# A change to a kernel

A Trainium2 kernel in raw Bass. Each change is traced through the code before it is run; then its result is given, and at the end why.

## The kernel

This version passes the check below.

~~~python
from contextlib import ExitStack
import concourse.bass as bass
from concourse import mybir
F32 = mybir.dt.float32
I32 = mybir.dt.int32
ALU = mybir.AluOpType
ACT = mybir.ActivationFunctionType
P = 128
FIELDS = 32
QUADS = P // FIELDS
BATCH = 512
DIM = 256
CHUNKS = DIM // P
GROUPS = BATCH // QUADS
PAIRS = GROUPS // 2
RING = 32
OCTET = 8
OCTETS = GROUPS // OCTET
OCTET_PAIRS = OCTET // 2
OCTET_COLS = OCTET * QUADS
BLOCK_OCTETS = ((0, 4), (4, 8), (8, 11), (11, 14), (14, 16))
BLOCKS = len(BLOCK_OCTETS)
WIDEST = 4 * OCTET_COLS
SLOTS = FIELDS // QUADS
H1 = 512
H2 = 256
N1 = H1 // P
N2 = H2 // P
DENSE = 16
def tower_kernel(nc, ids, tables, dense, w1, w2, vectors, y):
    with ExitStack() as ctx:
        def sb(name, shape, dt=F32):
            return ctx.enter_context(nc.sbuf_tensor(name, shape, dt))
        def psum(name, shape):
            return ctx.enter_context(nc.psum_tensor(name, shape, F32))
        def sem(name):
            return ctx.enter_context(nc.semaphore(name))
        ids_sb = sb("ids_sb", [P, GROUPS + 1], I32)
        idx = sb("idx", [P, GROUPS], I32)
        ident = sb("ident", [P, P])
        rows = sb("rows", [P, RING, DIM])
        xt = sb("xt", [P, 2, 2, DIM])
        z = sb("z", [P, SLOTS, BATCH])
        w1_sb = sb("w1_sb", [P, SLOTS, H1])
        w2_sb = sb("w2_sb", [P, N1, H2])
        vec_sb = sb("vec_sb", [P, N1 + 2 * N2])
        h1 = sb("h1", [P, N1, WIDEST])
        h2 = sb("h2", [P, N2, WIDEST])
        y_row = sb("y_row", [1, BATCH])
        b1 = vec_sb[:, 0:N1]
        b2 = vec_sb[:, N1:N1 + N2]
        w3 = vec_sb[:, N1 + N2:N1 + 2 * N2]
        xt_ps = psum("xt_ps", [P, 2, 2, DIM])
        gram_ps = psum("gram_ps", [P, 2, OCTET, P])
        act_ps = psum("act_ps", [P, 4, WIDEST])
        dve_ps = psum("dve_ps", [P, 4, WIDEST])
        h1_ps = [act_ps[:, 0, :], dve_ps[:, 0, :], act_ps[:, 1, :], dve_ps[:, 1, :]]
        h2_ps = [act_ps[:, 2, :], dve_ps[:, 2, :]]
        y_ps = act_ps[0:1, 3, :]
        ids_loaded = sem("ids_loaded")
        dense_loaded = sem("dense_loaded")
        w1_loaded = sem("w1_loaded")
        w2_loaded = sem("w2_loaded")
        vec_loaded = sem("vec_loaded")
        idx_ready = sem("idx_ready")
        ident_zeroed = sem("ident_zeroed")
        ident_ready = sem("ident_ready")
        rows_landed = [sem(f"rows_landed_{n}") for n in range(RING)]
        transposed = sem("transposed")
        xt_dve = sem("xt_dve")
        xt_act = sem("xt_act")
        gram_done = sem("gram_done")
        z_dve = sem("z_dve")
        z_act = sem("z_act")
        h1_done = sem("h1_done")
        h1_act = sem("h1_act")
        h1_dve = sem("h1_dve")
        h2_done = sem("h2_done")
        h2_act = sem("h2_act")
        h2_dve = sem("h2_dve")
        y_done = sem("y_done")
        y_copied = sem("y_copied")
        y_stored = sem("y_stored")
        z_by_quad = z[:].rearrange("p s (g q) -> p q g s", q=QUADS)
        def copy_dots(copy, quads, first, count):
            o, at = first // OCTET, first % OCTET
            for q in quads:
                for jq in range(QUADS):
                    lo = 1 if jq == 0 else 0
                    j0 = FIELDS * q + SLOTS * jq
                    last = copy(
                        z_by_quad[FIELDS * jq:FIELDS * (jq + 1), q, first:first + count, lo:SLOTS],
                        gram_ps[FIELDS * q:FIELDS * (q + 1), o % 2, at:at + count, j0 + lo:j0 + SLOTS])
            return last
        def block_cols(b):
            lo, hi = BLOCK_OCTETS[b]
            return OCTET_COLS * lo, OCTET_COLS * (hi - lo)
        def block_of_pair(stage_pair):
            for b in range(BLOCKS - 1):
                if stage_pair == OCTET_PAIRS * BLOCK_OCTETS[b][1] + 1:
                    return b
            return None
        block = ctx.enter_context(nc.Block())
        @block.sync
        def _(sp):
            sp.dma_start(ids_sb[:], ids).then_inc(ids_loaded, 16)
            sp.wait_ge(transposed, 2)
            sp.dma_start(z[0:FIELDS, 0, :], dense).then_inc(dense_loaded, 16)
            for n in range(SLOTS):
                sp.wait_ge(transposed, n + 3)
                sp.dma_start(w1_sb[:, n, :], w1[:, n, :]).then_inc(w1_loaded, 16)
            sp.wait_ge(transposed, SLOTS + 3)
            sp.dma_start(w2_sb[:], w2.rearrange("(k p) n -> p k n", p=P)).then_inc(w2_loaded, 16)
            sp.wait_ge(y_copied, BLOCKS)
            sp.dma_start(y.rearrange("b o -> o b"), y_row[:]).then_inc(y_stored, 16)
            sp.wait_ge(y_stored, 16)
        @block.gpsimd
        def _(pool):
            nc.gpsimd.memset(ident[:], 0.0).then_inc(ident_zeroed, 1)
            pool.wait_ge(ident_zeroed, 1)
            nc.gpsimd.affine_select(out=ident[:], in_=ident[:], compare_op=ALU.not_equal, fill=1.0,
                                    base=0, pattern=[[-1, P]], channel_multiplier=1).then_inc(ident_ready, 1)
            pool.wait_ge(idx_ready, 1)
            for g in range(GROUPS):
                if g == OCTET:
                    pool.wait_ge(idx_ready, 2)
                if g >= RING:
                    pool.wait_ge(transposed, g - RING + 1)
                pool.indirect_dma_start(rows[:, g % RING, :], None, tables,
                                        bass.IndirectOffsetOnAxis(idx[:, g:g + 1], 0)
                                        ).then_inc(rows_landed[g % RING], 16)
        @block.tensor
        def _(pe):
            def transpose_group(g, bank, place):
                pe.wait_ge(rows_landed[g % RING], 16 * (g // RING + 1))
                for k in range(CHUNKS):
                    last = nc.tensor.transpose(xt_ps[:, bank, place, P * k:P * (k + 1)],
                                               rows[:, g % RING, P * k:P * (k + 1)], ident[:])
                last.then_inc(transposed, 1)
            def gram_group(g, bank, place):
                for k in range(CHUNKS):
                    x = xt[:, bank, place, P * k:P * (k + 1)]
                    last = nc.tensor.matmul(gram_ps[:, g // OCTET % 2, g % OCTET, :], x, x,
                                            start=(k == 0), stop=(k == CHUNKS - 1))
                return last
            def transpose_pair(pair):
                for place in range(2):
                    transpose_group(2 * pair + place, pair % 2, place)
            def gram_pair(pair):
                octet = pair // OCTET_PAIRS
                if pair % OCTET_PAIRS == 0 and octet >= 2:
                    pe.wait_ge(z_dve, octet - 1)
                    pe.wait_ge(z_act, octet - 1)
                pe.wait_ge(xt_act if pair % 2 else xt_dve, pair // 2 + 1)
                gram_group(2 * pair, pair % 2, 0)
                gram_group(2 * pair + 1, pair % 2, 1).then_inc(gram_done, 1)
            def h1_part(b, features):
                col, n = block_cols(b)
                for m in features:
                    if m >= 2:
                        pe.wait_ge(h1_dve if m % 2 else h1_act, 2 * b + 1)
                    elif m == 0 and b:
                        pe.wait_ge(y_copied, b)
                    for s in range(SLOTS):
                        last = nc.tensor.matmul(h1_ps[m][:, 0:n], w1_sb[:, s, P * m:P * (m + 1)],
                                                z[:, s, col:col + n],
                                                start=(s == 0), stop=(s == SLOTS - 1))
                    last.then_inc(h1_done, 1)
            def h1_first(b):
                pe.wait_ge(z_dve, BLOCK_OCTETS[b][1])
                pe.wait_ge(z_act, BLOCK_OCTETS[b][1])
                if b == 0:
                    pe.wait_ge(dense_loaded, 16)
                    pe.wait_ge(w1_loaded, 16 * SLOTS)
                h1_part(b, (0, 1))
            def h2_all(b):
                _, n = block_cols(b)
                if b == 0:
                    pe.wait_ge(w2_loaded, 16)
                pe.wait_ge(h1_act, 2 * b + 2)
                for m in range(N2):
                    for k in range(N1):
                        if m == 0 and k == N1 - 1:
                            pe.wait_ge(h1_dve, 2 * b + 2)
                        last = nc.tensor.matmul(h2_ps[m][:, 0:n], w2_sb[:, k, P * m:P * (m + 1)],
                                                h1[:, k, 0:n], start=(k == 0), stop=(k == N1 - 1))
                    last.then_inc(h2_done, 1)
            def y_all(b):
                _, n = block_cols(b)
                if b == 0:
                    pe.wait_ge(vec_loaded, 16)
                for m in range(N2):
                    pe.wait_ge(h2_dve if m else h2_act, b + 1)
                    last = nc.tensor.matmul(y_ps[:, 0:n], w3[:, m:m + 1], h2[:, m, 0:n],
                                            start=(m == 0), stop=(m == N2 - 1))
                last.then_inc(y_done, 1)
            def mlp_at(pair):
                for stage, ahead in ((h1_first, 0), (lambda b: h1_part(b, (2, 3)), 1), (h2_all, 3), (y_all, 4)):
                    b = block_of_pair(pair - ahead)
                    if b is not None:
                        stage(b)
            pe.wait_ge(ident_ready, 1)
            transpose_pair(0)
            for pair in range(1, PAIRS - 1):
                transpose_pair(pair)
                gram_pair(pair - 1)
                mlp_at(pair)
            pair = PAIRS - 1
            transpose_group(2 * pair, 1, 0)
            gram_pair(pair - 1)
            transpose_group(2 * pair + 1, 0, 0)
            pe.wait_ge(xt_act, PAIRS // 2)
            gram_group(2 * pair, 1, 0)
            pe.wait_ge(xt_dve, PAIRS // 2 + 1)
            gram_group(2 * pair + 1, 0, 0).then_inc(gram_done, 1)
            h1_first(BLOCKS - 1)
            h1_part(BLOCKS - 1, (2, 3))
            h2_all(BLOCKS - 1)
            y_all(BLOCKS - 1)
        @block.vector
        def _(dve):
            dve.wait_ge(ids_loaded, 16)
            for lo, hi in ((0, OCTET), (OCTET, GROUPS)):
                nc.vector.tensor_tensor(idx[:, lo:hi], ids_sb[:, lo:hi],
                                        ids_sb[:, GROUPS:GROUPS + 1].to_broadcast([P, hi - lo]),
                                        ALU.add).then_inc(idx_ready, 1)
            def copy_pair(pair):
                dve.wait_ge(transposed, 2 * pair + 2)
                nc.vector.tensor_copy(xt[:, 0], xt_ps[:, 0]).then_inc(xt_dve, 1)
            def dots(first, count):
                dve.wait_ge(gram_done, (first + count) // 2)
                return copy_dots(nc.vector.tensor_copy, (0, 1), first, count)
            def h1_relu(b):
                _, n = block_cols(b)
                for m in (1, 3):
                    dve.wait_ge(h1_done, N1 * b + m + 1)
                    nc.vector.tensor_scalar(h1[:, m, 0:n], h1_ps[m][:, 0:n], b1[:, m:m + 1], 0.0,
                                            ALU.add, ALU.max).then_inc(h1_dve, 1)
            def h2_relu(b):
                _, n = block_cols(b)
                dve.wait_ge(h2_done, N2 * b + 2)
                nc.vector.tensor_scalar(h2[:, 1, 0:n], h2_ps[1][:, 0:n], b2[:, 1:2], 0.0,
                                        ALU.add, ALU.max).then_inc(h2_dve, 1)
            def y_copy(b):
                col, n = block_cols(b)
                dve.wait_ge(y_done, b + 1)
                nc.vector.tensor_copy(y_row[:, col:col + n], y_ps[:, 0:n]).then_inc(y_copied, 1)
            def mlp_at(pair):
                for stage, ahead in ((h1_relu, 1), (h2_relu, 3), (y_copy, 5)):
                    b = block_of_pair(pair - ahead)
                    if b is not None:
                        if stage == h1_relu and b == 0:
                            dve.wait_ge(vec_loaded, 16)
                        stage(b)
            for pair in range(0, PAIRS, 2):
                copy_pair(pair)
                if pair and pair % OCTET_PAIRS == 0:
                    dots(2 * pair - OCTET, OCTET).then_inc(z_dve, 1)
                mlp_at(pair)
            dots(GROUPS - OCTET, OCTET // 2)
            dve.wait_ge(transposed, GROUPS)
            nc.vector.tensor_copy(xt[:, 0, 0], xt_ps[:, 0, 0]).then_inc(xt_dve, 1)
            dots(GROUPS - OCTET // 2, OCTET // 2).then_inc(z_dve, 1)
            h1_relu(BLOCKS - 1)
            h2_relu(BLOCKS - 1)
            y_copy(BLOCKS - 1)
        @block.scalar
        def _(act):
            act.dma_start(vec_sb[:], vectors).then_inc(vec_loaded, 16)
            def copy_pair(pair):
                act.wait_ge(transposed, 2 * pair + 2)
                nc.scalar.copy(xt[:, 1], xt_ps[:, 1]).then_inc(xt_act, 1)
            def dots(first, count):
                act.wait_ge(gram_done, (first + count) // 2)
                return copy_dots(nc.scalar.copy, (2, 3), first, count)
            def h1_relu(b):
                _, n = block_cols(b)
                for m in (0, 2):
                    act.wait_ge(h1_done, N1 * b + m + 1)
                    nc.scalar.activation(h1[:, m, 0:n], h1_ps[m][:, 0:n], ACT.Relu,
                                         bias=b1[:, m:m + 1]).then_inc(h1_act, 1)
            def h2_relu(b):
                _, n = block_cols(b)
                act.wait_ge(h2_done, N2 * b + 1)
                nc.scalar.activation(h2[:, 0, 0:n], h2_ps[0][:, 0:n], ACT.Relu,
                                     bias=b2[:, 0:1]).then_inc(h2_act, 1)
            def mlp_at(pair):
                for stage, ahead in ((h1_relu, 0), (h2_relu, 2)):
                    b = block_of_pair(pair - ahead)
                    if b is not None:
                        if stage == h1_relu and b == 0:
                            act.wait_ge(vec_loaded, 16)
                        stage(b)
            for pair in range(1, PAIRS - 1, 2):
                copy_pair(pair)
                if pair % OCTET_PAIRS == OCTET_PAIRS - 1:
                    octet = pair // OCTET_PAIRS
                    dots(OCTET * octet, OCTET).then_inc(z_act, 1)
                mlp_at(pair)
            dots(GROUPS - OCTET, OCTET // 2)
            act.wait_ge(transposed, GROUPS - 1)
            nc.scalar.copy(xt[:, 1, 0], xt_ps[:, 1, 0]).then_inc(xt_act, 1)
            dots(GROUPS - OCTET // 2, OCTET // 2).then_inc(z_act, 1)
            h1_relu(BLOCKS - 1)
            h2_relu(BLOCKS - 1)
def interaction_weights(w_top1):
    import numpy as np
    out = np.zeros((QUADS, FIELDS, SLOTS, w_top1.shape[1]), w_top1.dtype)
    i, j = np.triu_indices(FIELDS, k=1)
    out[j // SLOTS, i, j % SLOTS] = w_top1[:len(i)]
    out[0, :DENSE, 0] = w_top1[len(i):]
    return out.reshape(P, SLOTS, -1)
def kernel(**inputs):
    import numpy as np
    import concourse.bacc as bacc
    from concourse.bass_utils import run_bass_kernel_spmd
    a = {name: np.asarray(x) for name, x in inputs.items()}
    tables = [a[f"tbl_{f}"] for f in range(FIELDS)]
    starts = np.cumsum([0] + [len(t) for t in tables[:-1]]).astype(np.int32)
    ids = a["ids"].reshape(GROUPS, QUADS, FIELDS).transpose(1, 2, 0).reshape(P, GROUPS)
    dense = np.zeros((FIELDS, BATCH), a["dense_ctx"].dtype)
    dense[:DENSE] = a["dense_ctx"].T
    arrays = {
        "ids": np.concatenate([ids, np.tile(starts, QUADS).reshape(P, 1)], axis=1),
        "tables": np.concatenate(tables, axis=0),
        "dense": dense,
        "w1": interaction_weights(a["W_top1"]),
        "w2": np.ascontiguousarray(a["W_top2"]),
        "vectors": np.ascontiguousarray(np.concatenate(
            [a[n].reshape(-1, P) for n in ("b_top1", "b_top2", "W_top3")], axis=0).T),
    }
    nc = bacc.Bacc("TRN2", target_bir_lowering=False, num_devices=1)
    args = [nc.dram_tensor(name, x.shape, mybir.dt.from_np(x.dtype), kind="ExternalInput").ap()
            for name, x in arrays.items()]
    y = nc.dram_tensor("y", (BATCH, 1), F32, kind="ExternalOutput").ap()
    tower_kernel(nc, *args, y)
    run = run_bass_kernel_spmd(nc, [arrays], core_ids=[0])
    return run.results[0]["y"]
~~~

## The check

Each version is built for the chip and then run in the instruction-level simulator with its race detector on. The run must end, and the outputs must be finite and agree with the reference within bounds. A version can fail by a data race, a semaphore race, a deadlock, NaN or inf, wrong values, a read of memory that it has not written, or a refusal by the build. The simulator fills memory that was never written with NaN and refuses most reads of bytes that still belong to an earlier tile.

## Change 1, to the kernel above

~~~diff
--- before.py
+++ after.py
@@ -13,21 +13,35 @@
 CHUNKS = DIM // P
 GROUPS = BATCH // QUADS
 PAIRS = GROUPS // 2
-RING = 32
+RING = 16
 OCTET = 8
 OCTETS = GROUPS // OCTET
 OCTET_PAIRS = OCTET // 2
 OCTET_COLS = OCTET * QUADS
-BLOCK_OCTETS = ((0, 4), (4, 8), (8, 11), (11, 14), (14, 16))
-BLOCKS = len(BLOCK_OCTETS)
-WIDEST = 4 * OCTET_COLS
+BLOCK = 128
+BLOCKS = BATCH // BLOCK
+BLOCK_PAIRS = BLOCK // QUADS // 2
 SLOTS = FIELDS // QUADS
 H1 = 512
 H2 = 256
 N1 = H1 // P
 N2 = H2 // P
 DENSE = 16
-def tower_kernel(nc, ids, tables, dense, w1, w2, vectors, y):
+U8 = mybir.dt.uint8
+ROW_BYTES = DIM * 4
+SP_GROUPS = (43, 84)
+ACT_GROUPS = (64, 112)
+SHARED_GROUP = 121
+SHARED_BY_SP = 112
+SINGLE_GROUPS = SP_GROUPS + (SHARED_GROUP,) + ACT_GROUPS
+SP_ROWS = P * len(SP_GROUPS) + SHARED_BY_SP
+ACT_ROWS = P * len(SINGLE_GROUPS) - SP_ROWS
+LOAD = 32
+ACT_ROWS_A_PAIR = 5
+GATHERED = tuple(g for g in range(GROUPS) if g not in SINGLE_GROUPS)
+IDLE_PASSES = 17
+DOT_SHARE = ((0, 3), (3, 6), (6, 8), (8, 8))
+def tower_kernel(nc, ids, single_ids, tables, dense, w1, w2, vectors, y):
     with ExitStack() as ctx:
         def sb(name, shape, dt=F32):
             return ctx.enter_context(nc.sbuf_tensor(name, shape, dt))
@@ -39,36 +53,44 @@
         idx = sb("idx", [P, GROUPS], I32)
         ident = sb("ident", [P, P])
         rows = sb("rows", [P, RING, DIM])
+        single_sb = sb("single_sb", [1, 2, SP_ROWS + ACT_ROWS], I32)
+        row_at = sb("row_at", [1, SP_ROWS + ACT_ROWS], I32)
+        single_rows = sb("single_rows", [P, len(SINGLE_GROUPS), DIM])
         xt = sb("xt", [P, 2, 2, DIM])
         z = sb("z", [P, SLOTS, BATCH])
         w1_sb = sb("w1_sb", [P, SLOTS, H1])
         w2_sb = sb("w2_sb", [P, N1, H2])
         vec_sb = sb("vec_sb", [P, N1 + 2 * N2])
-        h1 = sb("h1", [P, N1, WIDEST])
-        h2 = sb("h2", [P, N2, WIDEST])
+        h1 = sb("h1", [P, N1, BLOCK])
+        h2 = sb("h2", [P, N2, BLOCK])
         y_row = sb("y_row", [1, BATCH])
+        single_u8 = single_rows[:].bitcast(U8)
+        tables_u8 = tables.rearrange("r d -> (r d)").bitcast(U8)
         b1 = vec_sb[:, 0:N1]
         b2 = vec_sb[:, N1:N1 + N2]
         w3 = vec_sb[:, N1 + N2:N1 + 2 * N2]
         xt_ps = psum("xt_ps", [P, 2, 2, DIM])
         gram_ps = psum("gram_ps", [P, 2, OCTET, P])
-        act_ps = psum("act_ps", [P, 4, WIDEST])
-        dve_ps = psum("dve_ps", [P, 4, WIDEST])
+        act_ps = psum("act_ps", [P, 4, BLOCK])
+        dve_ps = psum("dve_ps", [P, 4, BLOCK])
         h1_ps = [act_ps[:, 0, :], dve_ps[:, 0, :], act_ps[:, 1, :], dve_ps[:, 1, :]]
         h2_ps = [act_ps[:, 2, :], dve_ps[:, 2, :]]
-        y_ps = act_ps[0:1, 3, :]
+        y_ps = dve_ps[0:1, 3, :]
         ids_loaded = sem("ids_loaded")
+        single_loaded = sem("single_loaded")
         dense_loaded = sem("dense_loaded")
         w1_loaded = sem("w1_loaded")
         w2_loaded = sem("w2_loaded")
         vec_loaded = sem("vec_loaded")
         idx_ready = sem("idx_ready")
+        row_summed = sem("row_summed")
+        row_at_ready = sem("row_at_ready")
         ident_zeroed = sem("ident_zeroed")
         ident_ready = sem("ident_ready")
         rows_landed = [sem(f"rows_landed_{n}") for n in range(RING)]
+        single_landed = [sem(f"single_landed_{n}") for n in range(len(SINGLE_GROUPS))]
         transposed = sem("transposed")
-        xt_dve = sem("xt_dve")
-        xt_act = sem("xt_act")
+        xt_ready = sem("xt_ready")
         gram_done = sem("gram_done")
         z_dve = sem("z_dve")
         z_act = sem("z_act")
@@ -82,35 +104,35 @@
         y_copied = sem("y_copied")
         y_stored = sem("y_stored")
         z_by_quad = z[:].rearrange("p s (g q) -> p q g s", q=QUADS)
-        def copy_dots(copy, quads, first, count):
+        def copy_dots(copy, quads, first, count, part=(0, 8)):
             o, at = first // OCTET, first % OCTET
-            for q in quads:
-                for jq in range(QUADS):
-                    lo = 1 if jq == 0 else 0
-                    j0 = FIELDS * q + SLOTS * jq
-                    last = copy(
-                        z_by_quad[FIELDS * jq:FIELDS * (jq + 1), q, first:first + count, lo:SLOTS],
-                        gram_ps[FIELDS * q:FIELDS * (q + 1), o % 2, at:at + count, j0 + lo:j0 + SLOTS])
+            pieces = [(q, jq) for q in quads for jq in range(QUADS)][part[0]:part[1]]
+            for q, jq in pieces:
+                lo = 1 if jq == 0 else 0
+                j0 = FIELDS * q + SLOTS * jq
+                last = copy(
+                    z_by_quad[FIELDS * jq:FIELDS * (jq + 1), q, first:first + count, lo:SLOTS],
+                    gram_ps[FIELDS * q:FIELDS * (q + 1), o % 2, at:at + count, j0 + lo:j0 + SLOTS])
             return last
-        def block_cols(b):
-            lo, hi = BLOCK_OCTETS[b]
-            return OCTET_COLS * lo, OCTET_COLS * (hi - lo)
-        def block_of_pair(stage_pair):
-            for b in range(BLOCKS - 1):
-                if stage_pair == OCTET_PAIRS * BLOCK_OCTETS[b][1] + 1:
-                    return b
-            return None
+        def fetch_rows(engine, kind, lo, hi):
+            _, starts = nc.values_load_multi_w_load_instructions(
+                row_at[:, lo:hi], engines=[kind], min_val=0, max_val=(tables.shape[0] - 1) * ROW_BYTES,
+                skip_runtime_bounds_check_because="each DMA checks its own address against the table's end")
+            for n, start in enumerate(starts):
+                group, p = divmod(lo + n, P)
+                yield engine.dma_start(single_u8[p:p + 1, group, :], tables_u8[bass.ds(start, ROW_BYTES)]
+                                       ).then_inc(single_landed[group], 16)
+        def stage_of(pair, delay):
+            b, at = divmod(pair - delay - OCTET_PAIRS + 1, BLOCK_PAIRS)
+            return b - 1 if at == 0 and 1 <= b < BLOCKS else None
         block = ctx.enter_context(nc.Block())
         @block.sync
         def _(sp):
             sp.dma_start(ids_sb[:], ids).then_inc(ids_loaded, 16)
-            sp.wait_ge(transposed, 2)
-            sp.dma_start(z[0:FIELDS, 0, :], dense).then_inc(dense_loaded, 16)
-            for n in range(SLOTS):
-                sp.wait_ge(transposed, n + 3)
-                sp.dma_start(w1_sb[:, n, :], w1[:, n, :]).then_inc(w1_loaded, 16)
-            sp.wait_ge(transposed, SLOTS + 3)
-            sp.dma_start(w2_sb[:], w2.rearrange("(k p) n -> p k n", p=P)).then_inc(w2_loaded, 16)
+            sp.wait_ge(row_at_ready, 1)
+            for lo in range(0, SP_ROWS, LOAD):
+                for _ in fetch_rows(sp, mybir.EngineType.SP, lo, min(lo + LOAD, SP_ROWS)):
+                    pass
             sp.wait_ge(y_copied, BLOCKS)
             sp.dma_start(y.rearrange("b o -> o b"), y_row[:]).then_inc(y_stored, 16)
             sp.wait_ge(y_stored, 16)
@@ -121,21 +143,28 @@
             nc.gpsimd.affine_select(out=ident[:], in_=ident[:], compare_op=ALU.not_equal, fill=1.0,
                                     base=0, pattern=[[-1, P]], channel_multiplier=1).then_inc(ident_ready, 1)
             pool.wait_ge(idx_ready, 1)
-            for g in range(GROUPS):
-                if g == OCTET:
+            for n, g in enumerate(GATHERED):
+                if n == RING:
                     pool.wait_ge(idx_ready, 2)
-                if g >= RING:
-                    pool.wait_ge(transposed, g - RING + 1)
-                pool.indirect_dma_start(rows[:, g % RING, :], None, tables,
+                if n >= RING:
+                    pool.wait_ge(transposed, GATHERED[n - RING] + 1)
+                pool.indirect_dma_start(rows[:, n % RING, :], None, tables,
                                         bass.IndirectOffsetOnAxis(idx[:, g:g + 1], 0)
-                                        ).then_inc(rows_landed[g % RING], 16)
+                                        ).then_inc(rows_landed[n % RING], 16)
         @block.tensor
         def _(pe):
             def transpose_group(g, bank, place):
-                pe.wait_ge(rows_landed[g % RING], 16 * (g // RING + 1))
+                if g in SINGLE_GROUPS:
+                    n = SINGLE_GROUPS.index(g)
+                    x = single_rows[:, n, :]
+                    pe.wait_ge(single_landed[n], 16 * P)
+                else:
+                    n = GATHERED.index(g)
+                    x = rows[:, n % RING, :]
+                    pe.wait_ge(rows_landed[n % RING], 16 * (n // RING + 1))
                 for k in range(CHUNKS):
                     last = nc.tensor.transpose(xt_ps[:, bank, place, P * k:P * (k + 1)],
-                                               rows[:, g % RING, P * k:P * (k + 1)], ident[:])
+                                               x[:, P * k:P * (k + 1)], ident[:])
                 last.then_inc(transposed, 1)
             def gram_group(g, bank, place):
                 for k in range(CHUNKS):
@@ -151,30 +180,30 @@
                 if pair % OCTET_PAIRS == 0 and octet >= 2:
                     pe.wait_ge(z_dve, octet - 1)
                     pe.wait_ge(z_act, octet - 1)
-                pe.wait_ge(xt_act if pair % 2 else xt_dve, pair // 2 + 1)
+                pe.wait_ge(xt_ready, pair + 1)
                 gram_group(2 * pair, pair % 2, 0)
                 gram_group(2 * pair + 1, pair % 2, 1).then_inc(gram_done, 1)
-            def h1_part(b, features):
-                col, n = block_cols(b)
-                for m in features:
-                    if m >= 2:
-                        pe.wait_ge(h1_dve if m % 2 else h1_act, 2 * b + 1)
-                    elif m == 0 and b:
-                        pe.wait_ge(y_copied, b)
-                    for s in range(SLOTS):
-                        last = nc.tensor.matmul(h1_ps[m][:, 0:n], w1_sb[:, s, P * m:P * (m + 1)],
-                                                z[:, s, col:col + n],
-                                                start=(s == 0), stop=(s == SLOTS - 1))
-                    last.then_inc(h1_done, 1)
+            def h1_part(b, m):
+                if m == 0 and b:
+                    pe.wait_ge(h2_act, b)
+                elif m == 1 and b:
+                    pe.wait_ge(y_copied, b)
+                elif m >= 2:
+                    pe.wait_ge(h1_dve if m % 2 else h1_act, 2 * b + 1)
+                for s in range(SLOTS):
+                    last = nc.tensor.matmul(h1_ps[m], w1_sb[:, s, P * m:P * (m + 1)],
+                                            z[:, s, BLOCK * b:BLOCK * (b + 1)],
+                                            start=(s == 0), stop=(s == SLOTS - 1))
+                last.then_inc(h1_done, 1)
             def h1_first(b):
-                pe.wait_ge(z_dve, BLOCK_OCTETS[b][1])
-                pe.wait_ge(z_act, BLOCK_OCTETS[b][1])
+                octets = (b + 1) * BLOCK_PAIRS // OCTET_PAIRS
+                pe.wait_ge(z_dve, octets)
+                pe.wait_ge(z_act, octets)
                 if b == 0:
                     pe.wait_ge(dense_loaded, 16)
                     pe.wait_ge(w1_loaded, 16 * SLOTS)
-                h1_part(b, (0, 1))
+                h1_part(b, 0)
             def h2_all(b):
-                _, n = block_cols(b)
                 if b == 0:
                     pe.wait_ge(w2_loaded, 16)
                 pe.wait_ge(h1_act, 2 * b + 2)
@@ -182,127 +211,147 @@
                     for k in range(N1):
                         if m == 0 and k == N1 - 1:
                             pe.wait_ge(h1_dve, 2 * b + 2)
-                        last = nc.tensor.matmul(h2_ps[m][:, 0:n], w2_sb[:, k, P * m:P * (m + 1)],
-                                                h1[:, k, 0:n], start=(k == 0), stop=(k == N1 - 1))
+                        last = nc.tensor.matmul(h2_ps[m], w2_sb[:, k, P * m:P * (m + 1)],
+                                                h1[:, k, :], start=(k == 0), stop=(k == N1 - 1))
                     last.then_inc(h2_done, 1)
             def y_all(b):
-                _, n = block_cols(b)
                 if b == 0:
                     pe.wait_ge(vec_loaded, 16)
-                for m in range(N2):
-                    pe.wait_ge(h2_dve if m else h2_act, b + 1)
-                    last = nc.tensor.matmul(y_ps[:, 0:n], w3[:, m:m + 1], h2[:, m, 0:n],
-                                            start=(m == 0), stop=(m == N2 - 1))
+                pe.wait_ge(h2_dve, b + 1)
+                for m in reversed(range(N2)):
+                    if m == 0:
+                        pe.wait_ge(h2_act, b + 1)
+                    last = nc.tensor.matmul(y_ps, w3[:, m:m + 1], h2[:, m, :],
+                                            start=(m == N2 - 1), stop=(m == 0))
                 last.then_inc(y_done, 1)
             def mlp_at(pair):
-                for stage, ahead in ((h1_first, 0), (lambda b: h1_part(b, (2, 3)), 1), (h2_all, 3), (y_all, 4)):
-                    b = block_of_pair(pair - ahead)
+                for stage, delay in ((h1_first, 0), (lambda b: h1_part(b, 1), 1), (lambda b: h1_part(b, 2), 2),
+                                     (lambda b: h1_part(b, 3), 3), (h2_all, 5), (y_all, 6)):
+                    b = stage_of(pair, delay)
                     if b is not None:
                         stage(b)
             pe.wait_ge(ident_ready, 1)
             transpose_pair(0)
-            for pair in range(1, PAIRS - 1):
+            for pair in range(1, PAIRS):
                 transpose_pair(pair)
                 gram_pair(pair - 1)
                 mlp_at(pair)
-            pair = PAIRS - 1
-            transpose_group(2 * pair, 1, 0)
-            gram_pair(pair - 1)
-            transpose_group(2 * pair + 1, 0, 0)
-            pe.wait_ge(xt_act, PAIRS // 2)
-            gram_group(2 * pair, 1, 0)
-            pe.wait_ge(xt_dve, PAIRS // 2 + 1)
-            gram_group(2 * pair + 1, 0, 0).then_inc(gram_done, 1)
-            h1_first(BLOCKS - 1)
-            h1_part(BLOCKS - 1, (2, 3))
-            h2_all(BLOCKS - 1)
-            y_all(BLOCKS - 1)
+            gram_pair(PAIRS - 1)
+            for _ in range(IDLE_PASSES):
+                nc.tensor.transpose(xt_ps[:, 0, 0, 0:P], ident[:], ident[:])
+            b = BLOCKS - 1
+            h1_first(b)
+            for m in range(1, N1):
+                h1_part(b, m)
+            h2_all(b)
+            y_all(b)
         @block.vector
         def _(dve):
             dve.wait_ge(ids_loaded, 16)
-            for lo, hi in ((0, OCTET), (OCTET, GROUPS)):
+            for lo, hi in ((0, RING + 1), (RING + 1, GROUPS)):
                 nc.vector.tensor_tensor(idx[:, lo:hi], ids_sb[:, lo:hi],
                                         ids_sb[:, GROUPS:GROUPS + 1].to_broadcast([P, hi - lo]),
                                         ALU.add).then_inc(idx_ready, 1)
+            dve.wait_ge(single_loaded, 16)
+            nc.vector.tensor_tensor(row_at[:], single_sb[:, 0, :], single_sb[:, 1, :],
+                                    ALU.add).then_inc(row_summed, 1)
+            dve.wait_ge(row_summed, 1)
+            nc.vector.tensor_scalar(row_at[:], row_at[:], ROW_BYTES, None, ALU.mult).then_inc(row_at_ready, 1)
             def copy_pair(pair):
                 dve.wait_ge(transposed, 2 * pair + 2)
-                nc.vector.tensor_copy(xt[:, 0], xt_ps[:, 0]).then_inc(xt_dve, 1)
-            def dots(first, count):
+                nc.vector.tensor_copy(xt[:, pair % 2], xt_ps[:, pair % 2]).then_inc(xt_ready, 1)
+            def dots(first, count, part):
                 dve.wait_ge(gram_done, (first + count) // 2)
-                return copy_dots(nc.vector.tensor_copy, (0, 1), first, count)
-            def h1_relu(b):
-                _, n = block_cols(b)
-                for m in (1, 3):
-                    dve.wait_ge(h1_done, N1 * b + m + 1)
-                    nc.vector.tensor_scalar(h1[:, m, 0:n], h1_ps[m][:, 0:n], b1[:, m:m + 1], 0.0,
-                                            ALU.add, ALU.max).then_inc(h1_dve, 1)
+                return copy_dots(nc.vector.tensor_copy, (0, 1), first, count, part)
+            def h1_relu(b, m):
+                dve.wait_ge(h1_done, N1 * b + m + 1)
+                nc.vector.tensor_scalar(h1[:, m, :], h1_ps[m], b1[:, m:m + 1], 0.0,
+                                        ALU.add, ALU.max).then_inc(h1_dve, 1)
             def h2_relu(b):
-                _, n = block_cols(b)
                 dve.wait_ge(h2_done, N2 * b + 2)
-                nc.vector.tensor_scalar(h2[:, 1, 0:n], h2_ps[1][:, 0:n], b2[:, 1:2], 0.0,
+                nc.vector.tensor_scalar(h2[:, 1, :], h2_ps[1], b2[:, 1:2], 0.0,
                                         ALU.add, ALU.max).then_inc(h2_dve, 1)
             def y_copy(b):
-                col, n = block_cols(b)
                 dve.wait_ge(y_done, b + 1)
-                nc.vector.tensor_copy(y_row[:, col:col + n], y_ps[:, 0:n]).then_inc(y_copied, 1)
+                nc.vector.tensor_copy(y_row[:, BLOCK * b:BLOCK * (b + 1)], y_ps).then_inc(y_copied, 1)
             def mlp_at(pair):
-                for stage, ahead in ((h1_relu, 1), (h2_relu, 3), (y_copy, 5)):
-                    b = block_of_pair(pair - ahead)
+                for stage, delay in ((lambda b: h1_relu(b, 1), 2), (lambda b: h1_relu(b, 3), 4),
+                                     (h2_relu, 6), (y_copy, 7)):
+                    b = stage_of(pair, delay)
                     if b is not None:
-                        if stage == h1_relu and b == 0:
-                            dve.wait_ge(vec_loaded, 16)
                         stage(b)
-            for pair in range(0, PAIRS, 2):
+            for pair in range(PAIRS - 1):
                 copy_pair(pair)
-                if pair and pair % OCTET_PAIRS == 0:
-                    dots(2 * pair - OCTET, OCTET).then_inc(z_dve, 1)
+                if pair == 2:
+                    dve.wait_ge(vec_loaded, 16)
+                octet, at = divmod(pair - 1, OCTET_PAIRS)
+                if octet >= 1 and DOT_SHARE[at][0] < DOT_SHARE[at][1]:
+                    last = dots(OCTET * (octet - 1), OCTET, DOT_SHARE[at])
+                    if DOT_SHARE[at][1] == 8:
+                        last.then_inc(z_dve, 1)
                 mlp_at(pair)
-            dots(GROUPS - OCTET, OCTET // 2)
-            dve.wait_ge(transposed, GROUPS)
-            nc.vector.tensor_copy(xt[:, 0, 0], xt_ps[:, 0, 0]).then_inc(xt_dve, 1)
-            dots(GROUPS - OCTET // 2, OCTET // 2).then_inc(z_dve, 1)
-            h1_relu(BLOCKS - 1)
-            h2_relu(BLOCKS - 1)
-            y_copy(BLOCKS - 1)
+            octet = GROUPS - OCTET
+            dots(octet, OCTET // 2, (0, 4))
+            copy_pair(PAIRS - 1)
+            dots(octet, OCTET // 2, (4, 8))
+            dots(octet + OCTET // 2, OCTET // 2, (0, 8)).then_inc(z_dve, 1)
+            b = BLOCKS - 1
+            h1_relu(b, 1)
+            h1_relu(b, 3)
+            h2_relu(b)
+            y_copy(b)
         @block.scalar
         def _(act):
+            act.dma_start(single_sb[:], single_ids).then_inc(single_loaded, 16)
             act.dma_start(vec_sb[:], vectors).then_inc(vec_loaded, 16)
-            def copy_pair(pair):
-                act.wait_ge(transposed, 2 * pair + 2)
-                nc.scalar.copy(xt[:, 1], xt_ps[:, 1]).then_inc(xt_act, 1)
-            def dots(first, count):
+            act.dma_start(z[0:FIELDS, 0, :], dense).then_inc(dense_loaded, 16)
+            def load_weights(pair):
+                if pair < SLOTS:
+                    act.wait_ge(transposed, 2 * pair + 2)
+                    act.dma_start(w1_sb[:, pair, :], w1[:, pair, :]).then_inc(w1_loaded, 16)
+                elif pair == SLOTS:
+                    act.dma_start(w2_sb[:], w2.rearrange("(k p) n -> p k n", p=P)).then_inc(w2_loaded, 16)
+            def all_rows():
+                act.wait_ge(row_at_ready, 1)
+                for lo in range(SP_ROWS, SP_ROWS + ACT_ROWS, LOAD):
+                    yield from fetch_rows(act, mybir.EngineType.Activation, lo,
+                                          min(lo + LOAD, SP_ROWS + ACT_ROWS))
+            rows_left = all_rows()
+            def some_rows(count):
+                for _ in range(count):
+                    next(rows_left, None)
+            def dots(first, count, part):
                 act.wait_ge(gram_done, (first + count) // 2)
-                return copy_dots(nc.scalar.copy, (2, 3), first, count)
-            def h1_relu(b):
-                _, n = block_cols(b)
-                for m in (0, 2):
-                    act.wait_ge(h1_done, N1 * b + m + 1)
-                    nc.scalar.activation(h1[:, m, 0:n], h1_ps[m][:, 0:n], ACT.Relu,
-                                         bias=b1[:, m:m + 1]).then_inc(h1_act, 1)
+                return copy_dots(nc.scalar.copy, (2, 3), first, count, part)
+            def h1_relu(b, m):
+                act.wait_ge(h1_done, N1 * b + m + 1)
+                nc.scalar.activation(h1[:, m, :], h1_ps[m], ACT.Relu, bias=b1[:, m:m + 1]).then_inc(h1_act, 1)
             def h2_relu(b):
-                _, n = block_cols(b)
                 act.wait_ge(h2_done, N2 * b + 1)
-                nc.scalar.activation(h2[:, 0, 0:n], h2_ps[0][:, 0:n], ACT.Relu,
-                                     bias=b2[:, 0:1]).then_inc(h2_act, 1)
+                nc.scalar.activation(h2[:, 0, :], h2_ps[0], ACT.Relu, bias=b2[:, 0:1]).then_inc(h2_act, 1)
             def mlp_at(pair):
-                for stage, ahead in ((h1_relu, 0), (h2_relu, 2)):
-                    b = block_of_pair(pair - ahead)
+                for stage, delay in ((lambda b: h1_relu(b, 0), 1), (lambda b: h1_relu(b, 2), 3), (h2_relu, 6)):
+                    b = stage_of(pair, delay)
                     if b is not None:
-                        if stage == h1_relu and b == 0:
-                            act.wait_ge(vec_loaded, 16)
                         stage(b)
-            for pair in range(1, PAIRS - 1, 2):
-                copy_pair(pair)
-                if pair % OCTET_PAIRS == OCTET_PAIRS - 1:
-                    octet = pair // OCTET_PAIRS
-                    dots(OCTET * octet, OCTET).then_inc(z_act, 1)
+            for pair in range(PAIRS - 1):
+                load_weights(pair)
+                if pair == 2:
+                    act.wait_ge(vec_loaded, 16)
+                octet, at = divmod(pair - 1, OCTET_PAIRS)
+                if octet >= 1 and DOT_SHARE[at][0] < DOT_SHARE[at][1]:
+                    last = dots(OCTET * (octet - 1), OCTET, DOT_SHARE[at])
+                    if DOT_SHARE[at][1] == 8:
+                        last.then_inc(z_act, 1)
                 mlp_at(pair)
-            dots(GROUPS - OCTET, OCTET // 2)
-            act.wait_ge(transposed, GROUPS - 1)
-            nc.scalar.copy(xt[:, 1, 0], xt_ps[:, 1, 0]).then_inc(xt_act, 1)
-            dots(GROUPS - OCTET // 2, OCTET // 2).then_inc(z_act, 1)
-            h1_relu(BLOCKS - 1)
-            h2_relu(BLOCKS - 1)
+                some_rows(ACT_ROWS_A_PAIR)
+            octet = GROUPS - OCTET
+            dots(octet, OCTET // 2, (0, 8))
+            dots(octet + OCTET // 2, OCTET // 2, (0, 8)).then_inc(z_act, 1)
+            b = BLOCKS - 1
+            h1_relu(b, 0)
+            h1_relu(b, 2)
+            h2_relu(b)
 def interaction_weights(w_top1):
     import numpy as np
     out = np.zeros((QUADS, FIELDS, SLOTS, w_top1.shape[1]), w_top1.dtype)
@@ -322,6 +371,8 @@
     dense[:DENSE] = a["dense_ctx"].T
     arrays = {
         "ids": np.concatenate([ids, np.tile(starts, QUADS).reshape(P, 1)], axis=1),
+        "single_ids": np.stack([ids[:, list(SINGLE_GROUPS)].T.reshape(-1),
+                                np.tile(starts, QUADS * len(SINGLE_GROUPS))])[None],
         "tables": np.concatenate(tables, axis=0),
         "dense": dense,
         "w1": interaction_weights(a["W_top1"]),
~~~

### Trace

1. Hunks in order.
- Constants: `RING` 32→16, four blocks of 128 columns, `BLOCK_PAIRS` = 16. `SINGLE_GROUPS` = (43, 84, 121, 64, 112), `SP_ROWS` = 368, `ACT_ROWS` = 640−368 = 272, `GATHERED` holds 123 groups.
- New SBUF: `single_sb`, `row_at`, `single_rows`, uint8 views. `y_ps` moves from `act_ps` to `dve_ps[0:1, 3, :]`.
- Semaphores: `single_loaded`, `row_summed`, `row_at_ready`, `single_landed`; `xt_ready` replaces `xt_dve` and `xt_act`.
- `copy_dots` takes `part`; `fetch_rows` and `stage_of` are new.
- SP fetches rows 0..367; dense, w1 and w2 loads move to ACT.
- Pool: the `idx_ready` 2 wait moves to `n == RING`; the ring is counted by n.
- PE: single or gathered source, new MLP delays, reversed y order, idle transposes.
- DVE: idx split at 17, `row_at`, all xt copies, dots spread over pairs.
- ACT: weight loads, five rows a pair, dots spread.
- Host: `single_ids`.

2. idx split. The first add covers columns 0..16. Before `wait_ge(idx_ready, 2)` Pool reads n = 0..15, which is g = 0..15 because the first single group is 43. Covered. Slot reuse waits `transposed >= GATHERED[n-16]+1`, and `transposed` counts groups in order, singles included, so the previous occupant has been transposed.

3. `row_at`. The host orders `single_ids` group-major with `starts` tiled 20 times, 640 entries, which matches `divmod(lo + n, P)`. The add waits on `single_loaded`, and the multiply waits on `row_summed`. The DVE multiplies in fp32: a sum below 2^24 is exact there, and ×1024 only shifts the exponent. Table sizes are not printed, so int32 range cannot be checked. The body of `values_load_multi_w_load_instructions` is not printed either, and nothing here rests on it.

4. Do ACT's rows arrive before PE needs them? The loop has 63 trips × 5 = 315 ≥ 272 rows.
- Rows 368..383 finish slot 2 (group 121): 112 from SP plus 16 gives 128 DMAs, meeting `16 * P` = 2048.
- Slot 3 (group 64, PE pair 32) ends at ACT row 144, issued at ACT pair 28. Slot 4 (group 112, PE pair 56) ends at row 272, ACT pair 54.
- ACT's waits up to pair 54: dots for octet 12 (`gram_done >= 52`, PE pair 52), and `h1_relu(2,0)` at pair 52 needing PE pair 51's `h1_first`. Both come before PE pair 56, so there is no cycle.

5. `stage_of`. It fires when pair − delay − 3 = 16b, returning b−1. Base pairs are 19, 35 and 51 for blocks 0, 1 and 2.
- PE block 0: h1 at 19..22, h2 at 24, y at 25.
- DVE: relu1 at 21, relu3 at 23, h2 at 25, y_copy at 26.
- ACT: relu0 at 20, relu2 at 22, h2 at 25.
- `h1_first(0)` needs `z_dve >= 4`. Octet 3 increments at (pair−1) = 4·4+2, pair 19. DVE pair 19 needs `transposed >= 40`, which PE gives before `mlp_at(19)`. Met.
- PE 21 needs `h1_act >= 1` from ACT 20, and PE 22 needs `h1_dve >= 1` from DVE 21, which precedes `copy_pair(22)`. PE 25 waits on `h2_dve`. DVE 25 needs `transposed >= 52`, given earlier in that PE trip, and `h2_done >= 2` from PE 24. All are satisfiable.

6. z counts. Increments come at pairs 7, 11, …, for octet−1 = 0, 1, …. The loop is `range(PAIRS - 1)`, last pair 62. For pair 59: divmod(58, 4) = (14, 2), so octet 13 completes and z = 14. Pair 61: (15, 0), part (0,3) of octet 14. Pair 62: (15, 1), part (3,6). Part (6,8) belongs to pair 63, which the loop never runs.

7. Does the tail supply it? The tail sets `octet = GROUPS - OCTET` = 120, groups 120..127, which is octet 15 only, with one `then_inc`. Pieces 6 and 7 of octet 14 are never copied on either engine, and z ends at 14+1 = 15 for both `z_dve` and `z_act`. `h1_first(3)` computes octets = 4·16//4 = 16 and executes `pe.wait_ge(z_dve, 16)`. No increment exists for it. In the passing code DVE incremented at pairs 4..60 (15 times) plus the tail, 16 in all, so the shortfall comes from the change. PE blocks there for ever, unless something stops the run earlier.

8. Earlier z waits. `gram_pair(60)` for octet 15 needs z ≥ 14, given at pair 59. It runs in PE trip 61. `gram_pair(8)`, PE trip 9, needs z ≥ 1 from pair 7, which needs only `gram_done >= 4` and `transposed >= 16`. PE reaches the tail.

9. gram banks. `gram_ps` is [P, 2, 8, 128] fp32, two banks per half. The dots for octet o read half o%2 after `gram_done >= 4(o+1)`, and PE rewrites that half only after z ≥ o+1 from both engines. DVE reads partitions 0..63 and ACT reads 64..127, different quadrants, which the Trainium skill's page "PSUM — Partial Sum Buffer" states may be accessed together. In the tail, groups 120..123 lie in the first bank of half 1, while PE writes 124..127 in the second. Half 0 is not rewritten after octet 14. No conflict.

10. xt. `transpose_pair(p)` writes bank p%2. PE's preceding `gram_pair(p-2)` waited `xt_ready >= p-1`, so copy p−2 is complete. `copy_pair(p)` overwrites `xt[:, p%2]` after `transposed >= 2p+2`. Those transposes follow gram p−2 on PE, and the Trainium skill's page "TensorE: Matmul & The Clock Gate" states that matmuls start and end in program order. The idle transposes into bank 0 follow `xt_ready >= 64`, after all copies. Closed.

11. `act_ps` bank.
- PE m=0 write, then the ACT relu under `h1_done`. PE m=2 waits `h1_act >= 2b+1`.
- `h2_all` waits `h1_act >= 2b+2`. The next block's m=0 waits `h2_act >= b`.
- Every hand-over has a wait.

12. `dve_ps` bank.
- m=1 waits `y_copied >= b`, and m=3 waits `h1_dve >= 2b+1`.
- h2 m=1 follows the `h1_dve >= 2b+2` wait placed at m=0, k=3.
- y waits `h2_dve >= b+1` before its first write.
- SBUF h1 rewrites wait on `h1_done` counts from matmuls issued after the previous `h2_all`, which orders the readers first.

13. Moved loads. w1 slices issue at ACT pairs 0..7, w2 at pair 8, and PE keeps its full-count waits. `vec_loaded` is awaited at pair 2 on both engines, before any bias read. The unwritten z pieces of octet 14 (columns 448..479) are read only by block 3's matmuls, which sit behind the wait of step 7.

14. Weighing. No race was found before the tail. The missing part (6,8) of octet 14 leaves both z semaphores at 15 against a wait for 16, on every schedule. That wait precedes the read of unwritten z, so the hang should come first. DVE, ACT and SP then wait on `h1_done` and `y_copied`. The residual risk is an earlier refusal or report around the register-addressed DMAs, which the printed lines do not decide. The forecast is a deadlock at `h1_first(3)`.

Verdict before the run: it deadlocks (chance of passing: 2 in 100).

### Result

The version deadlocked.

~~~text
DeadlockException: Deadlock detected!
simulate(): machine quiescent with 12 timeline(s) still parked — deadlock:
  Core 0: PE is stuck at I-2570 (EventSemaphore, just before kernel.py:194): z_dve (Sem135) is 15 and must be >= 16. Everything found on this core that adds to it has run; DVE I-2962 (TensorCopy, kernel.py:113) is the last in program order.
  Core 0: SP is stuck at I-1171 (DMACopy, kernel.py:137): y_copied (Sem144) is 3 and must be >= 4. DVE I-2970 (TensorCopy, kernel.py:276) would add 1, but comes 3 instructions after I-2964, where DVE is stuck.
  Core 0: DVE is stuck at I-2964 (TensorScalarPtr, kernel.py:268): h1_done (Sem137) is 12 and must be >= 14. PE I-2578 (Matmult, kernel.py:194) would add 1, but comes 8 instructions after I-2570, where PE is stuck; 3 more instructions would add to it.
  Core 0: PL is stuck at I-4038 (E
~~~

## Trying a fix

Steps 6 and 7 found this fault. `z_dve` at 15 against 16 is `h1_first(3)` on PE, missing the increment of octet 14 whose part (6, 8) belonged to pair 63. `h1_done` 12 and `y_copied` 3 on DVE and SP follow from it. ACT's tail needs the same repair for `z_act`.

~~~diff
--- before.py
+++ after.py
@@ -292,4 +292,5 @@
                 mlp_at(pair)
             octet = GROUPS - OCTET
+            dots(octet - OCTET, OCTET, DOT_SHARE[2]).then_inc(z_dve, 1)
             dots(octet, OCTET // 2, (0, 4))
             copy_pair(PAIRS - 1)
@@ -347,4 +348,5 @@
                 some_rows(ACT_ROWS_A_PAIR)
             octet = GROUPS - OCTET
+            dots(octet - OCTET, OCTET, DOT_SHARE[2]).then_inc(z_act, 1)
             dots(octet, OCTET // 2, (0, 8))
             dots(octet + OCTET // 2, OCTET // 2, (0, 8)).then_inc(z_act, 1)
~~~

Each tail now copies pieces 6 and 7 of groups 112 to 119, then raises its z count to 15, and octet 15 makes 16. The new wait is `gram_done >= 60`, which PE supplies in trip 60 without either tail. Half 0 of `gram_ps` is not rewritten afterwards. The remaining risk is a fault in block 3 or the final values that the hang hid; the counts there balance. Chance of passing: 90 in 100.

The patched version passed the check.

The run confirms that both counts reach 16, that octet 14's last pieces are written, and that outputs agree with no race reported; the patched version was not run on a chip. It cures the fault and gives up nothing of the change: two lines add the missing copies, one per engine, each with its own wait for `gram_done >= 60`, and the waits already in the code stay as they were. The two lines were tested together, so neither is proven alone.

## Why change 1 failed

The deciding rule comes from the code: in the loop a z count rises only when the share is not empty and `DOT_SHARE[at][1] == 8`. The empty share (8, 8) is skipped, so that holds only for `at` = 2 with `octet >= 1`, and `range(PAIRS - 1)` ends before the last such pair.

The kernel before the change also waited for 16, but its loop copied each of octets 0 to 14 whole in one trip, and its tail copied octet 15: 15 increments in the loop plus 1 in the tail, on each engine.

A chip would hang too: the Trainium skill's page "Debugging Trainium Hangs" names unsatisfiable semaphore waits as a cause of hangs.

The trace in hindsight. Steps 6 and 7 decided it, and both hold.

Step 4's list omits `h1_relu(2, 2)` at ACT pair 54, which needs `h1_done` ≥ 11 from PE pair 53, still before pair 56. Its no-cycle finding leaned on the unprinted `values_load_multi_w_load_instructions` adding no blocking wait, so step 3 was wrong to say that nothing rests on that body.

The failing run, by reaching the tail, settled step 14's doubt in the simulator: the build took the register-addressed DMAs and nothing was reported earlier. The patched version's agreeing outputs settle step 3's doubt on the range of `row_at` for these inputs. The pieces of `z` that step 13 found unwritten are written in the patched version.

To carry over. When a change spreads one unit of work over several loop trips and puts the increment on the last share, run the final trips by hand and check that the last unit's last share is issued by the loop or the tail. Then total the increments on each engine against the largest wait on that semaphore.
